# A change to a kernel

A Trainium2 kernel in raw Bass. Each change is traced through the code before it is run; then its result is given, and at the end why.

## The inputs

The reference program's inputs, by name, type and shape:

~~~text
x: float32 [32, 512, 512]
ctx_1024: float32 [32, 512, 512]
L0_ffn_w1: float32 [2048, 512]
L0_ffn_b1: float32 [2048]
L0_ffn_w2: float32 [512, 2048]
L0_ffn_b2: float32 [512]
~~~

## The kernel

This version passes the check below. Parts that the changes do not touch are left out, as marked.

~~~python
from contextlib import ExitStack
import concourse.bass as bass
from concourse import mybir
ALU = mybir.AluOpType
ACT = mybir.ActivationFunctionType
# ... lines 6 to 11 stand in the diff
LN_EPS = 1e-5
Q_EPS = 1e-8
ROUND_POS = 2.0 ** 23
UNIT = 2.0 ** -24
# ... lines 16 to 28 stand in the diff
    eng.wait_ge(sem, count)
def build(nc, x, ctx_in, w1, b1, w2, b2, out):
    NB, S, D = x.shape
    F = w1.shape[0]
    NI = S // P
    KD = D // P
    NF = F // P
# ... lines 36 to 52 stand in the diff
    w1_rows = w1.rearrange("(c p) d -> p c d", p=P)
# ... lines 54 to 60 stand in the diff
            return es.enter_context(nc.sbuf_tensor(name, shape, dt))
        def sem(name):
            return es.enter_context(nc.semaphore(name))
        xq = sb("xq", [P, NB * KD * S], F16)
        arena = xq[:, :].bitcast(F32)
        o = NF * D + NF * D // 2
        rs = [arena[:, o + n * ROW:o + (n + 1) * ROW].rearrange("p (i d) -> p i d", i=NI) for n in range(2)]
# ... lines 68 to 72 left out
        w1T = sb("w1T", [P, KD, F], F16)
        w2T = sb("w2T", [P, NF, D], F16)
        ident = sb("ident", [P, P])
        ident_b = sb("ident_b", [P, P], F16)
        ones = sb("ones", [P, P])
        diag = sb("diag", [P, P])
# ... lines 79 to 92 left out
        qa = zrow
        qb = sb("qb", [P, NU])
        minus_round = sb("minus_round", [P, 1])
        wmax = [sb("wmax1", [P, NF]), sb("wmax2", [P, KD])]
        sw = [sb("sw1", [P, NF]), sb("sw2", [P, KD])]
        isw = [sb("isw1", [P, NF]), sb("isw2", [P, KD])]
        brow = sb("brow", [NF, P])
        brow2 = sb("brow2", [KD, P])
# ... lines 101 to 106 stand in the diff
        is2 = sb("is2", [P, 1])
        cmax = sb("cmax", [P, 6])
        cs1 = sb("cs1", [P, NF])
        bq1 = sb("bq1", [P, NF])
        hm = sb("hm", [P, 3, NF])
        hs = sb("hs", [P, NF])
        hb = sb("hb", [P, NF])
        cs2 = sb("cs2", [P, KD])
        bq2 = sb("bq2", [P, KD])
# ... lines 116 to 129 stand in the diff
        w_stage = [arena[:, 0:NF * D], work[:, 0:4 * ROW]]
        w_int_rows = arena[:, NF * D:NF * D + NF * D // 2].bitcast(F16)
        decays, impulse = xt[XS - 1][:, 0, :], xt[XS - 1][:, 1, :]
        ps = es.enter_context(nc.psum_tensor("ps", [P, 8, BANK], F32))
# ... lines 134 to 151 left out
        x2_stored = [sem(f"x2_stored{n}") for n in range(XS)]
# ... lines 153 to 156 left out
        w_int = sem("w_int")
        w_turned = sem("w_turned")
        w_kept = sem("w_kept")
        b_turned = sem("b_turned")
        b_kept = sem("b_kept")
# ... lines 162 to 168 stand in the diff
        hid_ready = sem("hid_ready")
# ... lines 170 to 188 stand in the diff
        def batches(eng, step, peeled=0):
            for j in range(STRAIGHT):
                step(j, j % XS, j // XS)
            with eng.Fori(AHEAD, NG - peeled) as g:
                for n in range(XS):
# ... lines 194 to 210 stand in the diff
            eng.dma_start(ct[n], ctx_rows[bass.ds(j, 1)].rearrange("b p i d -> (b p) i d")).then_inc(ctx_loaded[n], 16)
        def weight_halves(j):
            at = {1: (0, 0), 2: (0, 1), 5: (1, 0), 6: (1, 1)}.get(j) if isinstance(j, int) else None
# ... lines 214 to 230 stand in the diff
                if isinstance(j, int) and j == XS - 1:
                    sp.wait_ge(dve_step, 1)
                if not is_first(j, XS):
                    sp.wait_ge(x2_stored[n], g * 16)
                sp.dma_start(xt[n], x_rows[bass.ds(j, 1)].rearrange("b p i d -> (b p) i d")).then_inc(x_loaded[n], 16)
                for w, h in weight_halves(j):
                    rows = (NF, KD)[w]
# ... lines 238 to 240 left out
                if isinstance(j, int) and j == 2:
                    sp.dma_start(brow[:, :], b1_rows).then_inc(b_loaded, 16)
                    sp.dma_start(brow2[:, :], b2_rows).then_inc(b_loaded, 16)
                if not is_first(j, 2):
                    store_x2(j - 2, (n - 2) % XS)
            batches(sp, phase_a)
# ... lines 247 to 298 stand in the diff
            gp.memset(half[:, :], 0.5)
            gp.memset(per_row[:, :], 1.0 / D)
            gp.memset(eps[:, :], LN_EPS)
            gp.memset(ones[:, :], 1.0)
# ... lines 303 to 308 left out
            gp.memset(ident_b[:, :], 0.0).then_inc(gp_step, 1)
            gp.wait_ge(gp_step, 1)
            for m, w in ((impulse, S), (ident[:, :], P), (ident_b[:, :], P)):
                last = gp.affine_select(out=m, in_=m, compare_op=ALU.not_equal, fill=1.0, base=0,
                                        pattern=[[-1, w]], channel_multiplier=1)
            last.then_inc(consts_ready, 1)
            def row_stats(pw, st, mean, done, base):
# ... lines 316 to 320 left out
                gp.tensor_tensor(t[2], me, mo, ALU.subtract).then_inc(done, 1)
                gp.wait_ge(done, base + 1)
                gp.tensor_tensor(mean, t[0], half[:, 0:n], ALU.mult)
                gp.tensor_tensor(t[3], t[1], per_row[:, 0:n], ALU.mult)
                gp.tensor_tensor(t[4], t[2], half[:, 0:n], ALU.mult).then_inc(done, 1)
                gp.wait_ge(done, base + 2)
                gp.tensor_tensor(t[5], t[3], eps[:, 0:n], ALU.add)
                gp.tensor_tensor(t[6], t[4], t[4], ALU.mult).then_inc(done, 1)
                gp.wait_ge(done, base + 3)
                gp.tensor_tensor(t[7], t[5], t[6], ALU.add).then_inc(done, 1)
# ... lines 331 to 342 left out
            def round_weights(w, k):
# ... lines 344 to 346 left out
                for c in range(rows):
                    row = quarter.rearrange("p (c d) -> p c d", c=rows)[:, c, :]
                    last = gp.tensor_scalar(row, row, isw[w][:, k * rows + c:k * rows + c + 1], ROUND_ANY, ALU.mult, ALU.add)
                last.then_inc(w_rounded, 1)
# ... lines 351 to 365 left out
        def _(act):
            def tile_stats(j, n, g):
                for m, i in enumerate(range(NI - ACT_TILES, NI)):
                    at = j * (2 * ACT_TILES) + 2 * m
                    if m == 0:
                        act.wait_ge(x_loaded[n], (g + 1) * 16)
                    wait_count(act, act_step, at)
                    mean = st1[:, n, i, 1:2]
                    act.activation(unused, xt[n][:, i, :], ACT.Copy, scale=1.0 / D, accum_out=mean).then_inc(act_step, 1)
                    act.wait_ge(act_step, at + 1)
                    act.activation(st1[:, n, i, 4:5], mean, ACT.Copy)
                    last = act.activation(unused, xt[n][:, i, :], ACT.Square, bias=mean, scale=-1.0, accum_out=st1[:, n, i, 2:3])
                    last.then_inc(act_step, 1)
            def scale_scan(j, n):
                act.wait_ge(stats1_ready, j + 1)
                for i in range(NI):
                    act.wait_ge(scan_ready, j * NI + i + 1)
                    wait_count(act, x2_done, (j - 2) * NI + i + 1)
                    act.activation(rs[n % 2][:, i, :], ps[:, i, :], ACT.Copy, scale=rstd1[:, n, i:i + 1]).then_inc(scan_scaled, 1)
            def int_weights(w, k):
# ... lines 386 to 389 left out
                act.activation(w_int_rows[:, span], w_stage[w][:, span], ACT.Identity, bias=minus_round[:, 0:1]).then_inc(w_int, 1)
            def keep_weights(w, k):
                if (w, k) == (0, 0):
                    act.wait_ge(b_turned, 1)
                    act.activation(b1c[:, :], ps[:, 7, 0:NF], ACT.Copy)
                    act.activation(b2c[:, :], ps[:, 7, NF:NF + KD], ACT.Copy).then_inc(b_kept, 1)
                for h in range(2):
                    act.wait_ge(w_turned, 8 * w + 2 * k + h + 1)
                    bank = ps[:, 4 + (2 * k + h) % 4, :].bitcast(F16)
                    if w == 0:
                        act.activation(w1T[:, 2 * h:2 * h + 2, k * 4 * P:(k + 1) * 4 * P], bank.rearrange("p (a f) -> p a f", a=2),
                                       ACT.Copy).then_inc(w_kept, 1)
                    else:
                        act.activation(w2T[:, 8 * h:8 * h + 8, k * P:(k + 1) * P], bank.rearrange("p (a f) -> p a f", a=8),
                                       ACT.Copy).then_inc(w_kept, 1)
# ... lines 405 to 422 left out
                            keep_weights(w, k)
            batches(act, phase_a, peeled=1)
            scale_scan(NB - 1, XS - 1)
            for k in range(2, 4):
# ... lines 427 to 478 stand in the diff
            def link(ins):
                chained[0] += 1
                ins.then_inc(dve_step, 1)
                dve.wait_ge(dve_step, chained[0])
            dve.wait_ge(consts_ready, 1)
            link(dve.tensor_tensor_scan(decay_mat, decays, impulse, 0.0, ALU.mult, ALU.add))
            def weight_scales(w, h):
# ... lines 486 to 491 left out
                dve.reciprocal(isw[w][:, part], sw[w][:, part]).then_inc(w_scale, 1)
            def make_x2(j, n):
                dve.wait_ge(stats1_ready, j + 1)
                def product(i):
                    dve.wait_ge(scan_scaled, j * NI + i + 1)
                    dve.scalar_tensor_tensor(rs[n % 2][:, i, :], xt[n][:, i, :], mean1[:, n, i:i + 1], rs[n % 2][:, i, :],
                                             ALU.subtract, ALU.mult).then_inc(prod_done, 1)
# ... lines 499 to 501 left out
                def add(i):
# ... lines 503 to 521 left out
            def phase_a(j, n, g):
                dve.wait_ge(x_loaded[n], (g + 1) * 16)
                for i in range(NI - ACT_TILES):
                    last = dve.bn_stats(st1[:, n, i, :], xt[n][:, i, :])
                last.then_inc(stats1_in, 1)
                if not is_first(j):
                    make_x2(j - 1, (n - 1) % XS)
                for w, h in weight_halves(j):
                    weight_scales(w, h)
            batches(dve, phase_a)
            make_x2(NB - 1, XS - 1)
# ... lines 533 to 539 stand in the diff
                link(dve.reciprocal(t[0], cs))
                link(dve.tensor_tensor(t[1], b, t[0], ALU.mult))
                link(dve.tensor_scalar(t[2], t[1], -ROUND_POS, ROUND_POS, ALU.max, ALU.min))
                link(dve.tensor_scalar(t[3], t[2], 0.0, ROUND_POS, ALU.max, ALU.add))
                link(dve.tensor_scalar(t[4], t[3], ROUND_POS, None, ALU.subtract))
                link(dve.tensor_scalar(t[5], t[2], 0.0, ROUND_POS, ALU.min, ALU.subtract))
# ... lines 546 to 550 left out
            dve.wait_ge(stats2_ready, NB)
            link(dve.tensor_tensor(zrow[:, :], zrow[:, :], rstd2[:, :], ALU.mult))
            link(dve.tensor_reduce(cmax[:, 0:1], zrow[:, :], AX.X, ALU.max))
            over_partitions(cmax[:, 0:1], 1)
            link(dve.tensor_scalar(s1[:, :], cmax[:, 1:2], Q_EPS, 1.0 / 255.0, ALU.max, ALU.mult))
            link(dve.reciprocal(is1[:, :], s1[:, :]))
            link(dve.tensor_scalar(qa[:, :], rstd2[:, :], is1[:, 0:1], UNIT, ALU.mult, ALU.mult))
            dve.scalar_tensor_tensor(qb[:, :], mean2[:, :], -1.0, qa[:, :], ALU.mult, ALU.mult).then_inc(q_scales, 1)
            link(dve.tensor_scalar(cs1[:, :], sw[0][:, :], s1[:, 0:1], None, ALU.mult))
# ... lines 560 to 599 stand in the diff
            link(dve.tensor_reduce(cmax[:, 2:3], hm[:, 2, :], AX.X, ALU.max))
            link(dve.tensor_scalar(cmax[:, 3:4], cmax[:, 2:3], 0.0, None, ALU.max))
            over_partitions(cmax[:, 3:4], 2)
            link(dve.tensor_scalar(s2[:, :], cmax[:, 1:2], Q_EPS, 1.0 / 255.0, ALU.max, ALU.mult))
# ... lines 604 to 609 stand in the diff
                for k in range(KD):
                    dve.tensor_scalar(diag_cs[:, k * P:(k + 1) * P], ident[:, :], cs2[:, k:k + 1], PER_UNIT, ALU.mult, ALU.mult)
                    last = dve.tensor_scalar(diag_bq[:, k * P:(k + 1) * P], ident[:, :], bq2[:, k:k + 1], None, ALU.mult)
# ... lines 613 to 648 stand in the diff
                pe.wait_ge(w_int, 4 * w + k + 1)
                if (w, k) == (0, 0):
                    pe.wait_ge(b_loaded, 32)
                    pe.transpose(ps[:, 7, 0:NF], brow[:, :], ident[0:NF, 0:NF])
                    pe.transpose(ps[:, 7, NF:NF + KD], brow2[:, :], ident[0:KD, 0:KD]).then_inc(b_turned, 1)
                    pe.wait_ge(b_kept, 1)
                for h in range(2):
                    wait_count(pe, w_kept, 8 * w + 2 * k + h - 3)
                    bank = ps[:, 4 + (2 * k + h) % 4, :].bitcast(F16)
                    for n in range(8):
                        if w == 0:
                            at = k * 4 * D + (n % 4) * D + (2 * h + n // 4) * P
                        else:
                            at = k * F + (8 * h + n) * P
                        last = pe.transpose(bank[:, n * P:(n + 1) * P], w_int_rows[:, at:at + P], ident_b[:, :])
                    last.then_inc(w_turned, 1)
            def phase_a(j, n, g):
# ... lines 666 to 668 left out
                for i in range(NI):
                    wait_count(pe, scan_scaled, (j - 1) * NI + i + 1)
                    for k in range(i + 1):
                        last = pe.matmul(ps[:, i, :], decay_mat[:, (i - k) * P:(i - k + 1) * P], ct[n][:, k, :],
                                         start=(k == 0), stop=(k == i))
                    last.then_inc(scan_ready, 1)
                if isinstance(j, int):
                    for w, k in weight_quarters(j - 2):
                        if w == 0:
                            turn_weights(w, k)
            batches(pe, phase_a)
            for k in range(4):
# ... lines 681 to 782 stand in the diff
    import concourse.bacc as _bacc
    from concourse import mybir as _mybir
    from concourse.bass_utils import run_bass_kernel_spmd as _run
    nc = _bacc.Bacc("TRN2", target_bir_lowering=False, num_devices=1)
# ... lines 787 to 796 left out
~~~

## The check

Each version is built for the chip and then run in the instruction-level simulator with its race detector on. The run must end, and the outputs must be finite and agree with the reference within bounds. A version can fail by a data race, a semaphore race, a deadlock, NaN or inf, wrong values, a read of memory that it has not written, or a refusal by the build. The simulator fills memory that was never written with NaN and refuses most reads of bytes that still belong to an earlier tile.

## Change 1, to the kernel above

~~~diff
--- before.py
+++ after.py
@@ -6,6 +6,7 @@
 AX = mybir.AxisListType
 F32 = mybir.dt.float32
 F16 = mybir.dt.float16
+U16 = mybir.dt.uint16
 P = 128
 BANK = 512
 DECAY = 0.9
@@ -16,13 +17,18 @@
 PER_UNIT = 2.0 ** 24
 ROUND_ANY = 1.5 * 2.0 ** 23
 XS = 4
-HQ = 8
-HB = 4
-KEPT = 6
-NK = 3
 ACT_TILES = 2
-TURN_AT, KEEP_AT = 2, 3
 AHEAD = 2
+RECOMPUTED = (3, 9, 15, 21, 27)
+HELD = 2
+NXQ = 3
+NKEEP = 8
+NPAIR = 3
+NTURN = 3
+HQ = 12
+EDGE = 4
+EARLY = 4
+FRESH_AT = {2: (6, 9), 3: (5, 8, 11), 4: (5, 7, 9, 11)}
 def wait_count(eng, sem, count):
     if isinstance(count, int) and count <= 0:
         return
@@ -36,17 +42,32 @@
     NU = NB * NI
     ROW = NI * D
     NP2 = NF // 2
-    NC = NF - 2 * KEPT
-    def spread_over(n, k):
-        return [(q + 1) * k // n > q * k // n for q in range(n)]
-    kept_b = spread_over(NP2, KEPT)
-    searched = [q for q in range(NP2) if not kept_b[q]]
-    kept_at = [q for q in range(NP2) if kept_b[q]]
-    order_b = [(NC // 2 + sum(kept_b[:q])) if kept_b[q] else q - sum(kept_b[:q]) for q in range(NP2)]
-    kept_c = spread_over(NF, 2 * KEPT)
-    order_c = [(NC + sum(kept_c[:q])) if kept_c[q] else q - sum(kept_c[:q]) for q in range(NF)]
-    place_c = {f: q for q, f in enumerate(order_c)}
-    assert D == BANK and S == BANK and NI == KD == 4 and NF % HQ == 0 and NB % XS == 0
+    held = list(range(NB - HELD, NB))
+    stored = [b for b in range(NB) if b not in held and b not in RECOMPUTED]
+    passing = [b for b in range(NB) if b not in RECOMPUTED]
+    copied = stored + held
+    per_group = len(stored) // len(RECOMPUTED)
+    NLOAD = len(stored) * NP2
+    assert per_group * len(RECOMPUTED) == len(stored)
+    turns_c = list(held)
+    for g, r in enumerate(RECOMPUTED):
+        turns_c += stored[g * per_group:(g + 1) * per_group] + [r]
+    fresh_in = {}
+    for g in range(len(RECOMPUTED)):
+        left = NF - (EARLY if g == 0 else 0)
+        for m in range(per_group):
+            at = HELD + g * (per_group + 1) + m
+            many = left // (per_group - m)
+            fresh_in[at] = (g, NF - left, many)
+            left -= many
+    def xq_slot(b):
+        if b in RECOMPUTED:
+            return NXQ + RECOMPUTED.index(b)
+        return passing.index(b) % NXQ
+    def copy_index(b, q):
+        return copied.index(b) * NP2 + q
+    direct = [(b, q) for b in range(NB) for q in range(NP2) if b in RECOMPUTED]
+    assert D == BANK and S == BANK and NI == KD == 4 and NB % XS == 0
     x_rows = x.rearrange("b (i p) d -> b p i d", p=P)
     ctx_rows = ctx_in.rearrange("b (i p) d -> b p i d", p=P)
     out_rows = out.rearrange("b (i p) d -> b p i d", p=P)
@@ -54,7 +75,7 @@
     w2_rows = w2.rearrange("(k p) f -> p k f", p=P)
     b1_rows = b1.rearrange("(c p) -> c p", p=P)
     b2_rows = b2.rearrange("(k p) -> k p", p=P)
-    h_dram = nc.dram_tensor("hidden_scratch", [NB, KEPT, P, 2 * S], F32, kind="Internal").ap()
+    h_dram = nc.dram_tensor("hidden_scratch", [len(stored), NP2, P, 2 * S], F32, kind="Internal").ap()
     x2_dram = nc.dram_tensor("x2_scratch", [NB, P, ROW], F32, kind="Internal").ap()
     with ExitStack() as es:
         def sb(name, shape, dt=F32):
@@ -101,6 +122,7 @@
         b1c = sb("b1c", [P, NF])
         b2c = sb("b2c", [P, KD])
         rb = sb("rb", [P, 10, NF])
+        hs_int, hb_int = wmax[0], isw[0]
         s1 = sb("s1", [P, 1])
         is1 = sb("is1", [P, 1])
         s2 = sb("s2", [P, 1])
@@ -116,14 +138,25 @@
         cs2_bc = sb("cs2_bc", [P, D])
         bq2_bc = sb("bq2_bc", [P, D])
         work = sb("work", [P, 4 * ROW + 2 * D])
-        x2t = [work[:, n * ROW:(n + 1) * ROW].rearrange("p (i d) -> p i d", i=NI) for n in range(2)]
+        slots_at = [0, ROW, 2 * ROW + ROW // 2]
+        x2t = [work[:, at:at + ROW].rearrange("p (i d) -> p i d", i=NI) for at in slots_at]
+        x2c = x2t
         qi = work[:, 2 * ROW:2 * ROW + ROW // 2].bitcast(F16).rearrange("p (i d) -> p i d", i=NI)
-        hkeep = [work[:, 2 * ROW + (n + 1) * 2 * S:2 * ROW + (n + 2) * 2 * S].rearrange("p (n t) -> p n t", n=2) for n in range(NK)]
         hmax = work[:, 4 * ROW:4 * ROW + NB * NF]
-        x2c = work[:, 0:ROW].rearrange("p (i d) -> p i d", i=NI)
-        hload = [work[:, at:at + 2 * S].rearrange("p (n t) -> p n t", n=2) for at in (ROW, ROW + 2 * S, 4 * ROW)]
-        ot = work[:, 2 * ROW:3 * ROW].rearrange("p (i d) -> p i d", i=NI)
-        hq = work[:, 3 * ROW:3 * ROW + HQ * S // 2].bitcast(F16).rearrange("p (n t) -> p n t", n=HQ)
+        ot = work[:, 2 * ROW:2 * ROW + 2 * D].rearrange("p (i d) -> p i d", i=2)
+        PAIR = 2 * S
+        o = NF * D
+        hkeep = [arena[:, o + n * PAIR:o + (n + 1) * PAIR].rearrange("p (n t) -> p n t", n=2) for n in range(NKEEP)]
+        o += NKEEP * PAIR
+        hheld = [arena[:, o + n * PAIR:o + (n + 1) * PAIR].rearrange("p (n t) -> p n t", n=2) for n in range(HELD * NP2)]
+        late_at = o
+        hload = hkeep + hheld[2:]
+        NRING = len(hload)
+        hq = [xq[:, n * S:(n + 1) * S] for n in range(HQ)]
+        o = 3 * ROW + ROW // 2
+        fresh_hq = [work[:, o + n * (S // 2):o + (n + 1) * (S // 2)].bitcast(F16) for n in range(8)]
+        o = late_at
+        fresh_hq += [arena[:, o + n * (S // 2):o + (n + 1) * (S // 2)].bitcast(F16) for n in range(NF - 8)]
         decay_mat = work[:, 4 * ROW:4 * ROW + S]
         diag_cs, diag_bq = ot[:, 0, :], ot[:, 1, :]
         unused = work[:, 4 * ROW + S:4 * ROW + S + D]
@@ -162,7 +195,7 @@
         diag_ready = sem("diag_ready")
         spread_ready = sem("spread_ready")
         q_scales = sem("q_scales")
-        x2_loaded = [sem(f"x2_loaded{n}") for n in range(2)]
+        x2_loaded = [sem(f"x2_loaded{n}") for n in range(3)]
         x_scaled = sem("x_scaled")
         x_turned = sem("x_turned")
         xq_kept = sem("xq_kept")
@@ -170,19 +203,21 @@
         sums_maxed = sem("sums_maxed")
         kept_maxed = sem("kept_maxed")
         h_scales = sem("h_scales")
-        h_ready = sem("h_ready")
+        fresh_ready = sem("fresh_ready")
+        fresh_scaled = sem("fresh_scaled")
         h_scaled = sem("h_scaled")
         acc_ready = sem("acc_ready")
         acc_read = sem("acc_read")
         out_scales = sem("out_scales")
         hq_used = sem("hq_used")
         h_copied = sem("h_copied")
-        h_stored = [sem(f"h_stored{n}") for n in range(NK)]
-        h_loaded = [sem(f"h_loaded{n}") for n in range(NK)]
-        x2c_loaded = sem("x2c_loaded")
+        h_stored = [sem(f"h_stored{n}") for n in range(NKEEP)]
+        h_loaded = [sem(f"h_loaded{n}") for n in range(NRING)]
+        x2c_loaded = [sem(f"x2c_loaded{n}") for n in range(3)]
         bias_added = sem("bias_added")
         out_ready = sem("out_ready")
-        out_stored = sem("out_stored")
+        out_stored = [sem(f"out_stored{n}") for n in range(3)]
+        tail_stored = sem("tail_stored")
         NG = NB // XS
         STRAIGHT = AHEAD * XS
         block = es.enter_context(nc.Block())
@@ -194,17 +229,6 @@
                     step(g * XS + n, n, g)
             for j in range(NB - peeled * XS, NB):
                 step(j, j % XS, j // XS)
-        def pairs(eng, step, straight=1):
-            for t in range(2 * straight):
-                step(t, t % 2, t // 2)
-            with eng.Fori(straight, NB // 2) as g:
-                for n in range(2):
-                    step(g * 2 + n, n, g)
-        def singles(eng, step, straight=1):
-            for b in range(straight):
-                step(b)
-            with eng.Fori(straight, NB) as b:
-                step(b)
         def is_first(j, n=1):
             return isinstance(j, int) and j < n
         def load_ctx(eng, j, n):
@@ -214,17 +238,35 @@
             return [at] if at else []
         def weight_quarters(j):
             return [(w, 2 * h + n) for w, h in weight_halves(j - 1) for n in range(2)] if isinstance(j, int) else []
-        def tp_banks(n):
-            return ps[:, 4 + 2 * n:6 + 2 * n, :].rearrange("p n e -> p (n e)").bitcast(F16)
+        tp_banks = ps[:, 6:8, :].rearrange("p n e -> p (n e)").bitcast(F16)
+        def pair_banks(b, q):
+            bank = 2 * ((b * NP2 + q) % NPAIR)
+            return ps[:, bank:bank + 2, :]
+        def xq_rows(b, k):
+            at = xq_slot(b) * (KD * S) + k * S
+            return xq[:, at:at + S]
+        def direct_count(b, q):
+            return direct.index((b, q)) + 1
+        def fresh_bank(c):
+            return ps[:, 2 + c % 4, :]
+        def acc_bank(i):
+            return ps[:, (0, 1, 6, 7)[i], :]
+        ring_turns = [s for s, b in enumerate(turns_c) if b not in RECOMPUTED]
+        def ring_place(c):
+            return ring_turns[c // NF], c % NF
+        def ring_chunk(s, q):
+            return ring_turns.index(s) * NF + q
+        def all_stored_here(eng, done):
+            for n in range(XS):
+                eng.wait_ge(done[n], 16 * NG)
         @block.sync
         def _(sp):
             def store_x2(j, n):
                 sp.wait_ge(x2_done, (j + 1) * NI)
                 sp.dma_start(x2_dram[bass.ds(j, 1)].rearrange("b p m -> (b p) m"),
                              xt[n].rearrange("p i d -> p (i d)")).then_inc(x2_stored[n], 16)
-            def load_x2(t, n):
-                sp.dma_start(x2t[n].rearrange("p i d -> p (i d)"),
-                             x2_dram[bass.ds(t, 1)].rearrange("b p m -> (b p) m")).then_inc(x2_loaded[n], 16)
+            def load_x2(t):
+                sp.dma_start(x2t[t % 3].rearrange("p i d -> p (i d)"), x2_dram[t]).then_inc(x2_loaded[t % 3], 16)
             def phase_a(j, n, g):
                 if is_first(j):
                     load_ctx(sp, 0, 0)
@@ -247,52 +289,28 @@
             store_x2(NB - 2, XS - 2)
             store_x2(NB - 1, XS - 1)
             sp.wait_ge(w_int, 8)
-            for t in range(2):
-                load_x2(t, t)
-            for n in range(XS):
-                sp.wait_ge(x2_stored[n], 16 * NG)
-            def store_kept(b, k):
-                sp.wait_ge(h_copied, b * KEPT + k + 1)
-                sp.dma_start(h_dram[bass.ds(b, 1), k].rearrange("b p m -> (b p) m"),
-                             hkeep[k % NK].rearrange("p n t -> p (n t)")).then_inc(h_stored[k % NK], 16)
-            def phase_b(t, n, g):
-                if not is_first(t, 2):
-                    sp.wait_ge(x_scaled, t - 1)
-                    load_x2(t, n)
-                if not is_first(t, 3):
-                    for k in range(KEPT):
-                        store_kept(t - 3, k)
-            pairs(sp, phase_b, straight=2)
-            for b in range(NB - 3, NB):
-                for k in range(KEPT):
-                    store_kept(b, k)
-            for n in range(NK):
-                sp.wait_ge(h_stored[n], 16 * NB * KEPT // NK)
-            sp.wait_ge(h_scales, 1)
-            def load_kept(b, k):
-                if k >= NK:
-                    sp.wait_ge(h_scaled, b * NF + place_c[NC + 2 * (k - NK) + 1] + 1)
+            for t in range(3):
+                load_x2(t)
+            for n, b in enumerate(stored):
+                for q in range(NP2):
+                    c = copy_index(b, q)
+                    sp.wait_ge(h_copied, c + 1)
+                    sp.dma_start(h_dram[n, q], hkeep[c % NKEEP].rearrange("p n t -> p (n t)")).then_inc(h_stored[c % NKEEP], 16)
+            for n in range(NKEEP):
+                sp.wait_ge(h_stored[n], 16 * (NLOAD // NKEEP))
+            for c in range(NLOAD):
+                if c < NKEEP:
+                    sp.wait_ge(kept_maxed, NLOAD)
                 else:
-                    wait_count(sp, h_scaled, (b - 1) * NF + place_c[NC + 2 * (k - NK + KEPT) + 1] + 1)
-                sp.dma_start(hload[k % NK].rearrange("p n t -> p (n t)"),
-                             h_dram[bass.ds(b, 1), k].rearrange("b p m -> (b p) m")).then_inc(h_loaded[k % NK], 16)
-            def store_out(b):
-                sp.wait_ge(out_ready, (b + 1) * NI)
-                sp.dma_start(out_rows[bass.ds(b, 1)].rearrange("b p i d -> (b p) i d"), x2c).then_inc(out_stored, 16)
-            def phase_c(b):
-                for k in range(KEPT - 1):
-                    load_kept(b, k)
-                if not is_first(b):
-                    store_out(b - 1)
-                load_kept(b, KEPT - 1)
-                wait_count(sp, out_stored, b * 16)
-                sp.dma_start(x2c.rearrange("p i d -> p (i d)"),
-                             x2_dram[bass.ds(b, 1)].rearrange("b p m -> (b p) m")).then_inc(x2c_loaded, 16)
-            singles(sp, phase_c)
+                    sp.wait_ge(h_scaled, 2 * (c - NKEEP + 2 + 1))
+                sp.dma_start(hload[c % NRING].rearrange("p n t -> p (n t)"), h_dram[c // NP2, c % NP2]).then_inc(h_loaded[c % NRING], 16)
+            last = len(turns_c) - 1
             for i in range(NI):
-                sp.wait_ge(out_ready, (NB - 1) * NI + i + 1)
-                sp.dma_start(out_rows[NB - 1, :, i, :], x2c[:, i, :]).then_inc(out_stored, 16)
-            sp.wait_ge(out_stored, 16 * (NB - 1 + NI))
+                sp.wait_ge(out_ready, last * NI + i + 1)
+                sp.dma_start(out_rows[turns_c[last], :, i, :], x2c[last % 3][:, i, :]).then_inc(tail_stored, 16)
+            sp.wait_ge(tail_stored, 16 * NI)
+            for n in range(3):
+                sp.wait_ge(out_stored[n], 16 * len([m for m in range(last) if m % 3 == n]))
         @block.gpsimd
         def _(gp):
             gp.memset(minus_round[:, :], -ROUND_ANY)
@@ -427,52 +445,83 @@
                 int_weights(1, k)
             for k in range(4):
                 keep_weights(1, k)
-            def keep_sums(b, places):
-                for q in places:
-                    if kept_b[q]:
-                        k = order_b[q] - NC // 2
-                        act.wait_ge(hid_ready, b * NP2 + q + 1)
-                        if k >= NK or not is_first(b):
-                            act.wait_ge(kept_maxed, b * KEPT + k - NK + 1)
-                            act.wait_ge(h_stored[k % NK], b * (16 * KEPT // NK) + 16 * (k // NK))
-                        act.activation(hkeep[k % NK], ps[:, 2 * (q % 2):2 * (q % 2) + 2, :], ACT.Copy).then_inc(h_copied, 1)
-            def phase_b(t, n, g):
+            def keep_sums(b, q):
+                if b in RECOMPUTED:
+                    return
+                c = copy_index(b, q)
+                act.wait_ge(hid_ready, b * NP2 + q + 1)
+                if b in held:
+                    if c == NLOAD:
+                        all_stored_here(act, x2_stored)
+                    into = hheld[c - NLOAD]
+                else:
+                    if c >= NKEEP:
+                        act.wait_ge(kept_maxed, c - NKEEP + 1)
+                        act.wait_ge(h_stored[c % NKEEP], 16 * (c // NKEEP))
+                    into = hkeep[c % NKEEP]
+                act.activation(into, pair_banks(b, q), ACT.Copy).then_inc(h_copied, 1)
+            def quantize(t, i):
+                if i == 0:
+                    act.wait_ge(x2_loaded[t % 3], 16 * (t // 3 + 1))
+                    wait_count(act, x_turned, t)
+                act.activation(qi[:, i, :], x2t[t % 3][:, i, :], ACT.Relu, bias=qb[:, t * NI + i:t * NI + i + 1],
+                               scale=qa[:, t * NI + i:t * NI + i + 1]).then_inc(x_scaled, 1)
+            def load_x2(t):
+                act.wait_ge(x_scaled, (t - 2) * NI)
+                act.wait_ge(x2_stored[t % XS], 16 * (t // XS + 1))
+                act.dma_start(x2t[t % 3].rearrange("p i d -> p (i d)"), x2_dram[t]).then_inc(x2_loaded[t % 3], 16)
+            act.wait_ge(q_scales, 1)
+            for t in range(NB + 2):
                 for i in range(NI):
-                    if not is_first(t, 2):
-                        keep_sums(t - 2, range(i * NP2 // NI, (i + 1) * NP2 // NI))
-                    if i == 0:
-                        act.wait_ge(x2_loaded[n], (g + 1) * 16)
-                    if i == 0 and is_first(t):
-                        act.wait_ge(q_scales, 1)
-                    if i == 0:
-                        wait_count(act, x_turned, t)
-                    u = t * NI + i
-                    last = act.activation(qi[:, i, :], x2t[n][:, i, :], ACT.Relu, bias=qb[:, bass.ds(u, 1)], scale=qa[:, bass.ds(u, 1)])
-                last.then_inc(x_scaled, 1)
-            pairs(act, phase_b, straight=2)
-            keep_sums(NB - 2, range(NP2))
-            keep_sums(NB - 1, range(NP2))
+                    if t >= 2:
+                        keep_sums(t - 2, 2 * i)
+                        keep_sums(t - 2, 2 * i + 1)
+                    if t < NB:
+                        quantize(t, i)
+                    if i == 1 and 1 <= t and t + 2 < NB:
+                        load_x2(t + 2)
+            def load_x2c(s):
+                act.wait_ge(out_stored[s % 3], 16 * (s // 3))
+                act.dma_start(x2c[s % 3].rearrange("p i d -> p (i d)"), x2_dram[turns_c[s]]).then_inc(x2c_loaded[s % 3], 16)
+            def store_out(s):
+                act.wait_ge(out_ready, (s + 1) * NI)
+                act.dma_start(out_rows[turns_c[s]], x2c[s % 3]).then_inc(out_stored[s % 3], 16)
+            def passed(c):
+                if c < HQ:
+                    return -1
+                s, q = ring_place(c - HQ)
+                return s * NF + q
+            act.wait_ge(x_scaled, (NB - 2) * NI)
+            act.dma_start(x2c[2].rearrange("p i d -> p (i d)"), x2_dram[turns_c[2]]).then_inc(x2c_loaded[2], 16)
             act.wait_ge(h_scales, 1)
-            def phase_c(b):
-                for q, f in enumerate(order_c):
-                    if is_first(b) and q == 0:
-                        for n in range(NK):
-                            act.wait_ge(h_stored[n], 16 * NB * KEPT // NK)
-                    if q < HQ - 1:
-                        wait_count(act, hq_used, (b - 1) * (NF - 1) + q + HQ + 1)
-                    elif q == HQ - 1:
-                        wait_count(act, acc_ready, b * NI)
+            next_out, out_at, next_x2 = 0, 0, 3
+            for c in range(len(copied) * NF):
+                s, q = ring_place(c)
+                pair = c // 2
+                if c >= HQ:
+                    at, place = ring_place(c - HQ)
+                    if place == NF - 1:
+                        act.wait_ge(acc_ready, (at + 1) * NI)
                     else:
-                        act.wait_ge(hq_used, b * (NF - 1) + q - HQ + 1)
-                    if kept_c[q]:
-                        k, half_of = divmod(f - NC, 2)
-                        act.wait_ge(h_loaded[k % NK], b * (16 * KEPT // NK) + 16 * (k // NK + 1))
-                        src = hload[k % NK][:, half_of, :]
-                    else:
-                        act.wait_ge(h_ready, b * NC + f + 1)
-                        src = ps[:, f % HB, :]
-                    act.activation(hq[:, q % HQ, :], src, ACT.Relu, bias=hb[:, f:f + 1], scale=hs[:, f:f + 1]).then_inc(h_scaled, 1)
-            singles(act, phase_c)
+                        act.wait_ge(hq_used, (c - HQ) // NF * (NF - 1) + place + 1)
+                if pair < HELD * NP2:
+                    src = hheld[pair]
+                else:
+                    n = pair - HELD * NP2
+                    if c % 2 == 0:
+                        act.wait_ge(h_loaded[n % NRING], 16 * (n // NRING + 1))
+                    src = hload[n % NRING]
+                act.activation(hq[c % HQ], src[:, c % 2, :], ACT.Relu, bias=hb[:, q:q + 1], scale=hs[:, q:q + 1]).then_inc(h_scaled, 1)
+                if next_out < len(turns_c) - 1 and passed(c) >= NF * (next_out + 1) + 8:
+                    store_out(next_out)
+                    next_out, out_at = next_out + 1, passed(c)
+                if next_x2 < min(len(turns_c), next_out + 3) and passed(c) >= max(out_at + 7, NF * (next_x2 - 1) - 2):
+                    load_x2c(next_x2)
+                    next_x2 += 1
+            for m in range(next_out, len(turns_c) - 1):
+                store_out(m)
+            for m in range(next_x2, len(turns_c)):
+                load_x2c(m)
         @block.vector
         def _(dve):
             chained = [0]
@@ -533,7 +582,7 @@
             def over_partitions(col, spread):
                 dve.tensor_scalar(diag[:, :], ident[:, :], col, None, ALU.mult).then_inc(diag_ready, 1)
                 dve.wait_ge(spread_ready, spread)
-                link(dve.tensor_reduce(cmax[:, 1:2], ps[:, 4, 0:P], AX.X, ALU.max))
+                link(dve.tensor_reduce(cmax[:, 1:2], ps[:, 7, 0:P], AX.X, ALU.max))
             def round_bias(b, cs, bq):
                 w = b.shape[1]
                 t = [rb[:, k, 0:w] for k in range(10)]
@@ -560,40 +609,30 @@
             dve.wait_ge(b_kept, 1)
             round_bias(b1c[:, :], cs1[:, :], bq1[:, :])
             def max_sums(b, q):
-                dve.wait_ge(hid_ready, b * NP2 + q + 1)
-                dve.tensor_reduce(hmax[:, bass.ds(b * NF + 2 * order_b[q], 2)], ps[:, 2 * (q % 2):2 * (q % 2) + 2, :],
-                                  AX.X, ALU.max).then_inc(sums_maxed, 1)
-            def max_kept(b, q):
-                k = kept_at.index(q)
-                dve.wait_ge(h_copied, b * KEPT + k + 1)
-                dve.tensor_reduce(hmax[:, bass.ds(b * NF + 2 * order_b[q], 2)], hkeep[k % NK], AX.X, ALU.max).then_inc(kept_maxed, 1)
-            def keep_xq(b, n):
-                if is_first(b):
-                    for m in range(XS):
-                        dve.wait_ge(x2_stored[m], 16 * NG)
+                if (b, q) in direct:
+                    dve.wait_ge(hid_ready, b * NP2 + q + 1)
+                    src, done = pair_banks(b, q), sums_maxed
+                else:
+                    c = copy_index(b, q)
+                    dve.wait_ge(h_copied, c + 1)
+                    src, done = hheld[c - NLOAD] if b in held else hkeep[c % NKEEP], kept_maxed
+                dve.tensor_reduce(hmax[:, b * NF + 2 * q:b * NF + 2 * q + 2], src, AX.X, ALU.max).then_inc(done, 1)
+            def keep_xq(b):
                 dve.wait_ge(x_turned, b + 1)
-                dve.tensor_copy(xq[:, bass.ds(b * (KD * S), KD * S)], tp_banks(n)).then_inc(xq_kept, 1)
-            def max_pairs(b, places):
-                for q in places:
-                    if not kept_b[q]:
-                        max_sums(b, q)
-                    if q >= 1 and kept_b[q - 1]:
-                        max_kept(b, q - 1)
-                    elif q == 0 and not is_first(b):
-                        max_kept(b - 1, NP2 - 1)
-            def phase_b(t, n, g):
-                if not is_first(t, 2):
-                    max_pairs(t - 2, range(KEEP_AT))
-                if not is_first(t):
-                    keep_xq(t - 1, 1 - n)
-                if not is_first(t, 2):
-                    max_pairs(t - 2, range(KEEP_AT, NP2))
-            pairs(dve, phase_b, straight=2)
-            phase_b(NB, 0, NB // 2)
-            max_pairs(NB - 1, range(NP2))
-            max_kept(NB - 1, NP2 - 1)
-            dve.wait_ge(sums_maxed, NB * (NP2 - KEPT))
-            dve.wait_ge(kept_maxed, NB * KEPT)
+                if b == 0:
+                    dve.wait_ge(w_int, 8)
+                if b >= 1:
+                    dve.wait_ge(hid_ready, (b - 1) * NP2)
+                at = xq_slot(b) * (KD * S)
+                dve.tensor_copy(xq[:, at:at + KD * S], tp_banks).then_inc(xq_kept, 1)
+            keep_xq(0)
+            for b in range(NB):
+                for q in range(NP2):
+                    if q == 2 and b + 1 < NB:
+                        keep_xq(b + 1)
+                    max_sums(b, q)
+            dve.wait_ge(sums_maxed, len(direct))
+            dve.wait_ge(kept_maxed, len(copied) * NP2)
             link(dve.tensor_reduce(hm[:, 0, :], hmax.rearrange("p (b f) -> p f b", f=NF), AX.X, ALU.max))
             link(dve.scalar_tensor_tensor(hm[:, 1, :], hm[:, 0, :], PER_UNIT, cs1[:, :], ALU.mult, ALU.mult))
             link(dve.tensor_tensor(hm[:, 2, :], hm[:, 1, :], bq1[:, :], ALU.add))
@@ -604,6 +643,8 @@
             link(dve.reciprocal(is2[:, :], s2[:, :]))
             dve.tensor_scalar(hs[:, :], cs1[:, :], is2[:, 0:1], None, ALU.mult)
             dve.tensor_scalar(hb[:, :], bq1[:, :], is2[:, 0:1], UNIT, ALU.mult, ALU.mult).then_inc(h_scales, 1)
+            link(dve.tensor_scalar(hs_int[:, :], cs1[:, :], is2[:, 0:1], PER_UNIT, ALU.mult, ALU.mult))
+            link(dve.tensor_scalar(hb_int[:, :], bq1[:, :], is2[:, 0:1], None, ALU.mult))
             def output_scales():
                 link(dve.tensor_scalar(cs2[:, :], sw[1][:, :], s2[:, 0:1], None, ALU.mult))
                 round_bias(b2c[:, :], cs2[:, :], bq2[:, :])
@@ -613,36 +654,53 @@
                 last.then_inc(diag_ready, 1)
             def keep_output_scales():
                 dve.wait_ge(spread_ready, 3)
-                dve.tensor_copy(cs2_bc[:, :], ps[:, 5, :])
-                dve.tensor_copy(bq2_bc[:, :], ps[:, 6, :]).then_inc(out_scales, 1)
-            def scale_out(b, tiles=range(NI)):
-                for i in tiles:
-                    dve.wait_ge(acc_ready, b * NI + i + 1)
-                    wait_count(dve, out_ready, (b - 1) * NI + i + 1)
-                    dve.tensor_tensor(ot[:, i, :], ps[:, 4 + i, :], cs2_bc[:, :], ALU.mult).then_inc(acc_read, 1)
-            def add_bias(b, i):
-                if is_first(b) and i == 0:
+                dve.tensor_copy(cs2_bc[:, :], ps[:, 2, :])
+                dve.tensor_copy(bq2_bc[:, :], ps[:, 3, :]).then_inc(out_scales, 1)
+            def scale_out(s, i):
+                dve.wait_ge(acc_ready, s * NI + i + 1)
+                wait_count(dve, out_ready, s * NI + i - 1)
+                dve.tensor_tensor(ot[:, i % 2, :], acc_bank(i), cs2_bc[:, :], ALU.mult).then_inc(acc_read, 1)
+            def add_bias(s, i):
+                if s == 0 and i == 0:
                     dve.wait_ge(out_scales, 1)
-                dve.wait_ge(x2c_loaded, (b + 1) * 16)
-                dve.tensor_tensor(x2c[:, i, :], x2c[:, i, :], bq2_bc[:, :], ALU.add).then_inc(bias_added, 1)
-            def add_out(b, i):
-                dve.wait_ge(bias_added, b * NI + i + 1)
-                dve.wait_ge(acc_read, b * NI + i + 1)
-                dve.tensor_tensor(x2c[:, i, :], x2c[:, i, :], ot[:, i, :], ALU.add).then_inc(out_ready, 1)
-            def phase_c(b):
-                if is_first(b):
-                    output_scales()
+                if i == 0 and s < 2:
+                    dve.wait_ge(x2_loaded[s], 16 * ((NB - HELD + s) // 3 + 1))
+                elif i == 0:
+                    dve.wait_ge(x2c_loaded[s % 3], 16 * (s // 3 + (1 if s % 3 == 2 else 0)))
+                dve.tensor_tensor(x2c[s % 3][:, i, :], x2c[s % 3][:, i, :], bq2_bc[:, :], ALU.add).then_inc(bias_added, 1)
+            def add_out(s, i):
+                dve.wait_ge(bias_added, s * NI + i + 1)
+                dve.wait_ge(acc_read, s * NI + i + 1)
+                dve.tensor_tensor(x2c[s % 3][:, i, :], x2c[s % 3][:, i, :], ot[:, i % 2, :], ALU.add).then_inc(out_ready, 1)
+            def round_fresh(g, f):
+                if f >= 8 and g == 0:
+                    dve.wait_ge(h_scaled, 4)
+                elif g > 0:
+                    dve.wait_ge(acc_ready, NI * (HELD + g * (per_group + 1)))
+                dve.wait_ge(fresh_ready, g * NF + f + 1)
+                dve.tensor_scalar(fresh_hq[f].bitcast(U16), fresh_bank(g * NF + f), hs_int[:, f:f + 1], hb_int[:, f:f + 1],
+                                  ALU.mult, ALU.add).then_inc(fresh_scaled, 1)
+            for f in range(EARLY):
+                round_fresh(0, f)
+            output_scales()
+            for s in range(len(turns_c)):
+                if s == 0:
                     keep_output_scales()
                 else:
-                    scale_out(b - 1)
-                    for i in range(NI):
-                        add_out(b - 1, i)
+                    scale_out(s - 1, 0)
+                    for i in range(1, NI):
+                        scale_out(s - 1, i)
+                        add_out(s - 1, i - 1)
+                    add_out(s - 1, NI - 1)
+                g, f, many = fresh_in.get(s, (0, 0, 0))
                 for i in range(NI):
-                    add_bias(b, i)
-            singles(dve, phase_c, straight=2)
+                    if i < many:
+                        round_fresh(g, f + i)
+                    add_bias(s, i)
+            last = len(turns_c) - 1
             for i in range(NI):
-                scale_out(NB - 1, (i,))
-                add_out(NB - 1, i)
+                scale_out(last, i)
+                add_out(last, i)
         @block.tensor
         def _(pe):
             def turn_weights(w, k):
@@ -681,102 +739,86 @@
                 turn_weights(1, k)
             def spread(turn):
                 pe.wait_ge(diag_ready, turn)
-                pe.matmul(ps[:, 4, 0:P], ones[:, :], diag[:, :], start=True, stop=True).then_inc(spread_ready, 1)
+                pe.matmul(ps[:, 7, 0:P], ones[:, :], diag[:, :], start=True, stop=True).then_inc(spread_ready, 1)
             pe.wait_ge(w_kept, 16)
             spread(1)
             def first_product(bank, b, f):
                 for k in range(KD):
-                    last = pe.matmul(ps[:, bank, :], w1T[:, k, f * P:(f + 1) * P], xq[:, bass.ds(b * (KD * S) + k * S, S)],
-                                     start=(k == 0), stop=(k == KD - 1))
+                    last = pe.matmul(bank, w1T[:, k, f * P:(f + 1) * P], xq_rows(b, k), start=(k == 0), stop=(k == KD - 1))
                 return last
+            def pair_free(b, q):
+                if (b, q) in direct:
+                    pe.wait_ge(sums_maxed, direct_count(b, q))
+                else:
+                    pe.wait_ge(h_copied, copy_index(b, q) + 1)
             def hidden(b, q):
                 if q == 0:
                     pe.wait_ge(xq_kept, b + 1)
-                if q >= 2:
-                    before, bb = q - 2, b
-                else:
-                    before, bb = q - 2 + NP2, b - 1
-                if not is_first(bb, 0):
-                    if kept_b[before]:
-                        pe.wait_ge(h_copied, bb * KEPT + order_b[before] - NC // 2 + 1)
-                    else:
-                        pe.wait_ge(sums_maxed, bb * (NP2 - KEPT) + searched.index(before) + 1)
-                first_product(2 * (q % 2), b, 2 * order_b[q])
-                first_product(2 * (q % 2) + 1, b, 2 * order_b[q] + 1).then_inc(hid_ready, 1)
-            def turn_x(b, n):
-                pe.wait_ge(x_scaled, b + 1)
-                wait_count(pe, xq_kept, b - 1)
+                turn = b * NP2 + q - NPAIR
+                if turn >= 0:
+                    pair_free(turn // NP2, turn % NP2)
+                banks = pair_banks(b, q)
+                first_product(banks[:, 0, :], b, 2 * q)
+                first_product(banks[:, 1, :], b, 2 * q + 1).then_inc(hid_ready, 1)
+            def turn_x(b):
+                pe.wait_ge(x_scaled, (b + 1) * NI)
+                wait_count(pe, xq_kept, b)
                 for k in range(KD):
                     for i in range(NI):
-                        last = pe.transpose(tp_banks(n)[:, k * S + i * P:k * S + (i + 1) * P], qi[:, i, k * P:(k + 1) * P], ident_b[:, :])
+                        last = pe.transpose(tp_banks[:, k * S + i * P:k * S + (i + 1) * P], qi[:, i, k * P:(k + 1) * P], ident_b[:, :])
                 last.then_inc(x_turned, 1)
-            def phase_b(t, n, g):
-                if not is_first(t, 2):
-                    for q in range(TURN_AT):
-                        hidden(t - 2, q)
-                if not is_first(t):
-                    turn_x(t - 1, 1 - n)
-                if not is_first(t, 2):
-                    for q in range(TURN_AT, NP2):
-                        hidden(t - 2, q)
-            pairs(pe, phase_b, straight=2)
-            phase_b(NB, 0, NB // 2)
-            for q in range(NP2):
-                hidden(NB - 1, q)
+            turn_x(0)
+            for b in range(NB):
+                for q in range(NP2):
+                    if q == 2 and b + 1 < NB:
+                        turn_x(b + 1)
+                    hidden(b, q)
+            def fresh_chunk(g, f):
+                c = g * NF + f
+                if c < 4:
+                    turn = NB * NP2 - 3 + c // 2
+                    pair_free(turn // NP2, turn % NP2)
+                elif c < 6:
+                    pe.wait_ge(out_scales, 1)
+                wait_count(pe, fresh_scaled, c - 3)
+                first_product(fresh_bank(c), RECOMPUTED[g], f).then_inc(fresh_ready, 1)
+            def second_product(s, i, q):
+                first, final = q == 0, q == NF - 1
+                fresh = turns_c[s] in RECOMPUTED
+                if i == 0:
+                    if fresh:
+                        pe.wait_ge(fresh_scaled, RECOMPUTED.index(turns_c[s]) * NF + q + 1)
+                    else:
+                        pe.wait_ge(h_scaled, ring_chunk(s, q) + 1)
+                if first:
+                    wait_count(pe, acc_read, (s - 1) * NI + i + 1)
+                src = fresh_hq[q] if fresh else hq[ring_chunk(s, q) % HQ]
+                last = pe.matmul(acc_bank(i), src[:, i * P:(i + 1) * P], w2T[:, q, :], start=first, stop=final)
+                if final:
+                    last.then_inc(acc_ready, 1)
+                elif i == NI - 1 and not fresh:
+                    last.then_inc(hq_used, 1)
+            for f in range(EARLY):
+                fresh_chunk(0, f)
             spread(2)
-            def hidden_chunk(b, f):
-                if f >= HB:
-                    pe.wait_ge(h_scaled, b * NF + place_c[f - HB] + 1)
-                else:
-                    wait_count(pe, h_scaled, (b - 1) * NF + place_c[f - HB + NC] + 1)
-                first_product(f % HB, b, f).then_inc(h_ready, 1)
-            def second_product(b, q):
-                pe.wait_ge(h_scaled, b * NF + q + 1)
+            for s in range(len(turns_c)):
                 for i in range(NI):
-                    if q == 0:
-                        wait_count(pe, acc_read, (b - 1) * NI + i + 1)
-                    last = pe.matmul(ps[:, 4 + i, :], hq[:, q % HQ, i * P:(i + 1) * P], w2T[:, order_c[q], :],
-                                     start=(q == 0), stop=(q == NF - 1))
-                    if q == NF - 1:
-                        last.then_inc(acc_ready, 1)
-                if q < NF - 1:
-                    last.then_inc(hq_used, 1)
-            LAG = 4
-            GAP = 2
-            def phase_c(b):
-                per = -(-NF // NC)
-                late = list(range(NF - LAG, NF))
-                own = list(range(NF - LAG))
-                if is_first(b):
-                    for f in range(NC):
-                        hidden_chunk(b, f)
-                        if f == NC - 3:
-                            pe.wait_ge(diag_ready, 3)
-                            pe.matmul(ps[:, 5, :], ones[:, :], diag_cs, start=True, stop=True)
-                            pe.matmul(ps[:, 6, :], ones[:, :], diag_bq, start=True, stop=True).then_inc(spread_ready, 1)
-                    pe.wait_ge(out_scales, 1)
-                    for q in own:
-                        second_product(b, q)
-                    return
-                for f in range(NC):
-                    hidden_chunk(b, f)
-                    if late:
-                        for q in late[:per]:
-                            second_product(b - 1, q)
-                        late = late[per:]
-                        left = GAP
-                    elif left > 1:
-                        left -= 1
-                    else:
-                        for q in own[:per]:
-                            second_product(b, q)
-                        own = own[per:]
-                for q in own:
-                    second_product(b, q)
-            pe.wait_ge(sums_maxed, NB * len(searched))
-            singles(pe, phase_c)
-            for q in range(NF - LAG, NF):
-                second_product(NB - 1, q)
+                    for q in range(EDGE):
+                        second_product(s, i, q)
+                g, f, many = fresh_in.get(s, (0, 0, 0))
+                for q in range(EDGE, NF - EDGE):
+                    for i in range(NI):
+                        second_product(s, i, q)
+                    if many and q in FRESH_AT[many]:
+                        fresh_chunk(g, f + FRESH_AT[many].index(q))
+                    if s == 0 and q == NF - EDGE - 1:
+                        pe.wait_ge(diag_ready, 3)
+                        pe.wait_ge(fresh_scaled, 2)
+                        pe.matmul(ps[:, 2, :], ones[:, :], diag_cs, start=True, stop=True)
+                        pe.matmul(ps[:, 3, :], ones[:, :], diag_bq, start=True, stop=True).then_inc(spread_ready, 1)
+                for i in range(NI):
+                    for q in range(NF - EDGE, NF):
+                        second_product(s, i, q)
 _INS = ["x", "ctx_1024", "L0_ffn_w1", "L0_ffn_b1", "L0_ffn_w2", "L0_ffn_b2"]
 def kernel(**inputs):
     import numpy as _np
~~~

### Trace

1. The hunks in order.
- Constants: `U16`, `RECOMPUTED`, `HELD`, `NXQ`, `NKEEP`, `NPAIR`, `HQ = 12`, `EDGE`, `EARLY`, `FRESH_AT`.
- Schedules: `held`, `stored`, `copied`, `turns_c`, `fresh_in`, `xq_slot`.
- `h_dram` becomes `[len(stored), NP2, P, 2*S]`.
- `hs_int`, `hb_int` alias `wmax[0]`, `isw[0]`.
- Layout: three `x2t` slots, `x2c = x2t`, a two-row `ot`; `hkeep`, `hheld`, `hload`, `hq` and half of `fresh_hq` move into `xq`/`arena`.
- Semaphores: three `x2_loaded`, `x2c_loaded`, `out_stored`; `fresh_ready`, `fresh_scaled`, `tail_stored`.
- `pairs` and `singles` go; `tp_banks` is banks 6-7, pairs rotate over 0-5, `acc_bank` is 0, 1, 6, 7.
- SP, ACT, DVE, PE: phases b and c unrolled; spreads move to banks 7, 2, 3.

2. Sizes. D = S = 512, NI = KD = 4, ROW = 2048. `2*i, 2*i+1` over four i give NP2 = 8, NF = 16. `RECOMPUTED` up to 27 suggests NB = 32: held = 30, 31; 25 stored; `per_group` = 5; NLOAD = 200; NRING = 8 + 14 = 22. `turns_c` is 30, 31, five stored, 3, five stored, 9, and so on, ending in 27.

3. Arena, in fp32 words (16 per partition-row unit of 1024; total 32768). xq slots 0-7 cover 0-8192; `hkeep` 8192-16384; `hheld` 16384-32768; `rs` 12288-16384; `w_int_rows` 8192-12288. `xt` is defined in lines left out; the wait `all_stored_here` indicates it lies under `hheld`. All fits.

4. Does `hkeep` overwrite `w_int_rows` or `rs` too early? The first `keep_sums` waits on `hid_ready`, issued by PE after the weight transposes, and follows `q_scales` from DVE after the last `make_x2`. Both are ordered. `keep_xq(0)` waits on `w_int` 8, which frees `w_stage[0]`.

5. SP's first loads. `load_x2(0..2)` now run with no `x2_stored` wait next to them. `x_loaded` reloads in phase a waited `x2_stored[n] >= g*16` for g ≥ 1, so batches 0-2 had landed. Slot 2 is work 5120-7168, inside `w_stage[1]`, freed by `w_int` 8.

6. ACT `load_x2(t+2)`, issued in turn t after `quantize(t, 1)`. It waits `x_scaled >= t*4`, so batch t-1, the slot's previous reader, is finished. It also waits `x2_stored[t%4] >= 16*(t//4+1)`; later stores on that semaphore were only issued after SP waited for the earlier. `x2_loaded` has one DMA per slot in flight, as each is awaited by `quantize` first.

7. `fresh_in`. g = 0: left 12, many = 2, 2, 2, 3, 3. g ≥ 1: left 16, many = 3, 3, 3, 3, 4. All keys exist in `FRESH_AT`, positions lie in 4..11, and DVE's `i < many` covers them.

8. PSUM in phase b. PE `turn_x(b+1)` waits `xq_kept >= b+1`; `keep_xq(b+1)` waits `x_turned` and `hid_ready >= b*8`, freeing slots three back. Deadlock? PE `hidden(b, q)` needs the copy of turn-3; ACT at t = b+2 copies pairs 0, 1, then `quantize(b+2, 0)` waits `x_turned >= b+2`, given after `hidden(b,1)` and needing `x_scaled` from turn b+1. That resolves. `hidden(b+1, 0)` needs `keep_xq(b+1)`, done on DVE after `max_sums(b,1)`. No cycle.

9. End of phase b. Pairs 253, 254, 255 use 2·(253%3)=2, 4, 0. `fresh_chunk(0,0..1)` (banks 2, 3) waits for turn 253, chunks 2-3 (banks 4, 5) for 254. These match. `spread(2)` writes bank 7 after `diag_ready` 2, after the last `keep_xq`. Accumulator banks 0, 1 are first written after `h_scaled` 1, after ACT's copy of 255; bank 7 was read before `h_scales`.

10. SP reload into `hload`. For c < 8: `kept_maxed >= 200` and all `h_stored` at 16·25, so `hkeep` is free. For 8 ≤ c < 22 the target is `hheld[c-6]`, read as pair c-6, finished at `h_scaled` = 2(c-5); the wait is `2*(c-8+3)` = 2(c-5). For c ≥ 22 the prior content, load c-22, is pair c-6 again. The same count closes it.

11. `fresh_hq[0..7]`: o = 6144 + 1024 = 7168, eight of 256 words, to 9216. `hmax` is 8192-8704, so `fresh_hq[4]`, `[5]` overlay it. They are written after the `link`ed reduce of `hmax`, on DVE. `fresh_hq[8..15]` cover `hheld[0..1]`, pairs 0-1, freed at `h_scaled` 4, which is the wait. For g > 0, `acc_ready >= 4*(2+6g)`: g = 1 gives 32, turns 0-7 complete, turn 7 being the previous recomputed batch.

12. `hq` occupies xq F16 0-6144, slots 0-2, written after `h_scales`, which follows all `hidden` products via `kept_maxed` 216. Recomputed slots 3-7 start at 6144 and are untouched. Reuse waits: c = 12 waits `hq_used` 1; increments come at i = 3, 15 per ring turn; place 15 uses `acc_ready`. The counts agree.

13. `ot`, `diag_cs`, `diag_bq` at 4096-5120 overlay `qi`; written after phase b. `scale_out(0,0)` follows `keep_output_scales`, which waited for the matmuls reading them. Banks 2, 3: written after `fresh_scaled` 2; chunks 4, 5 wait `out_scales`. `scale_out(s,i)` waits `out_ready >= 4s+i-1`, the add of i-2, issued earlier in order 0,1,add0,2,add1.

14. x2c slots. Batch 30 sits in slot 0, 31 in slot 1; waits `16*(30//3+1)` = 176 and 176, eleven loads each. The last reader `quantize(31)` precedes `h_scales`. Slot 2: batch 29 done at `x_scaled` 120 = (NB-2)·4. `x2c_loaded`: s=2 → 16, s=3 → 16, s=5 → 32, s=6 → 32. `load_x2c(s)` waits `out_stored >= 16*(s//3)`, and `next_x2 < next_out+3` ensures that store was issued.

15. Deadlock from ACT's blocking waits? `store_out(m)` fires once `passed >= 16(m+1)+8`; `out_ready` for m needs only `acc_ready` of m and `add_bias(m)`. `add_bias(s)` needs `load_x2c(s)`, fired at `passed >= 16(s-1)-2` or later, with s-3 stored. PE turn s+1 needs `acc_read` of s, behind `add_bias(s)` on DVE. Across recomputed turn 7: ACT reaches turn 8 chunks; c at q = 12 of turn 8 has passed = 128. Before, passed ≤ 111 while PE is in turn 7. `load_x2c(7)` needs next_out ≥ 5 (passed ≥ 88) and passed ≥ 95, reached during turn 6. `load_x2c(8)` needs next_out 6 (passed 104), then passed ≥ 111: chunk q = 11 of turn 8, waiting on `acc_ready` of turn 6. It proceeds. At the end, last c has passed 16·30+3 = 483; `load_x2c(31)` needs next_out 29 (passed 472) and 479. Reached.

16. The U16 write. `fresh_hq.bitcast(U16)` receives acc·cs1·is2·2^24 + bq1·is2, an integer read as an fp16 subnormal, matching ACT's `UNIT` scaling. It has no Relu: negatives must saturate to 0 and round to nearest. The Trainium skill does not say how DVE converts negative fp32 to uint16. If it wraps, five batches come out as NaN or wrong. `hs_int`, `hb_int` are `link`ed before first use.

17. Weighing. Every traced reuse has a matching count. Open: the conversion of step 16, and `hheld` against `xt`, closed by `all_stored_here(act, x2_stored)` at c = 200. The riskiest access is the reload into `hheld`, closed by `h_scaled >= 2*(c-NKEEP+3)`. A pass is forecast, with wrong values from the conversion as the main alternative.

Verdict before the run: it passes the check (chance of passing: 62 in 100).

### Result

The version passed the check. It also gave the right result on a Trainium2 chip.

## Why change 1 passed

A near version failed with a data race:

~~~text
PsumBankConflict: PSUM bank conflict (core 0): Activation READ(ps) and the earlier DVE READ(ps) both use PSUM bank 0, partitions 0-31, and nothing orders them: the earlier instruction is DVE instruction #897 and engine Activation is only synchronized with DVE instructions through #883.
Prior Instruction I-5536 : DVE TensorReduce wait:S[hid_ready]>=256 out=[dt.float32@work_set+8702:[[9216, 128], [1, 2]]] in=[dt.float32@ps_set:[[4096, 128], [512, 2], [1, 512]]] op=AluOpType.max axis=AxisListType.X  update:S[sums_maxed]++1
[cut]
~~~

From that version to this one:

~~~diff
--- before.py
+++ after.py
@@ -67,5 +67,5 @@
     def copy_index(b, q):
         return copied.index(b) * NP2 + q
-    direct = [(b, q) for b in range(NB) for q in range(NP2) if b in RECOMPUTED or (b, q) == (NB - 1, NP2 - 1)]
+    direct = [(b, q) for b in range(NB) for q in range(NP2) if b in RECOMPUTED]
     assert D == BANK and S == BANK and NI == KD == 4 and NB % XS == 0
     x_rows = x.rearrange("b (i p) d -> b p i d", p=P)
@@ -633,5 +633,5 @@
                     max_sums(b, q)
             dve.wait_ge(sums_maxed, len(direct))
-            dve.wait_ge(kept_maxed, len(copied) * NP2 - 1)
+            dve.wait_ge(kept_maxed, len(copied) * NP2)
             link(dve.tensor_reduce(hm[:, 0, :], hmax.rearrange("p (b f) -> p f b", f=NF), AX.X, ALU.max))
             link(dve.scalar_tensor_tensor(hm[:, 1, :], hm[:, 0, :], PER_UNIT, cs1[:, :], ALU.mult, ALU.mult))
~~~

Each product pair in `pair_banks(b, q)` has exactly one reading engine. `keep_sums` returns early only for `b in RECOMPUTED`, so ACT copies every other pair. `direct` holds only `b in RECOMPUTED`, so DVE reads PSUM for just those pairs. For the rest it waits on `h_copied` and reads `hkeep` or `hheld`.

The near version added `(NB - 1, NP2 - 1)` to `direct`, while ACT's `keep_sums` copy of that pair into `hheld` stayed. The message is cut before it prints the ACT instruction, but once `hid_ready` reaches 256 that copy is ACT's only remaining read of bank 0: `pair_free` made PE wait for the copy of pair 252 before it wrote pair 255. The message fits this pair. `hid_ready>=256` is 31·8+7+1. Offset 8702 is `hmax` at 8192 plus 31·16+14. Pair 255 starts at bank 2·(255 mod 3) = 0. I-5536 and ACT's copy were both released by `hid_ready`, with no wait between them.

The deciding rule stands in the message and in the Trainium skill, "PSUM — Partial Sum Buffer": two engines may not use one bank and quadrant at once, even if both only read. The skill reports an error status and wrong data for colliding readers on trn2. The near version on a chip: not run.

The second difference follows from the first. With pair 255 reduced from `hheld`, `kept_maxed` reaches 27·8 = 216, and the wait `len(copied) * NP2` replaces 215.

The trace in hindsight. The counted reuses in steps 9 to 15 carried the forecast, and they recount correctly. No step asked whether ACT and DVE could both read one pair of banks, the place where the near version broke. For the pair banks, steps 8 and 9 checked that PE waits before it rewrites them, not that each pair has a single reader.

Step 6 is false in "`x2_stored[t%4] >= 16*(t//4+1)`": with t the turn, the wait is `x2_stored[(t+2)%4] >= 16*((t+2)//4+1)`.

Step 2 guessed NB = 32, which the message's 256 and 8702 confirm. Steps 3 and 17 inferred the place of `xt` from a wait, as its definition is left out. The aside in step 3, "16 per partition-row unit of 1024", does not recount: the 32768 words are 32 units of 1024. Step 16 left the uint16 conversion open. The right result on the chip settles it for the tested inputs.

To carry over. When a change divides PSUM results between an ACT copy and a direct DVE reduce, check that the two selection conditions are exact complements, or that a wait orders the two readers. A shared wait on the matmul's semaphore does not keep two readers of one bank apart.
